# A change to a kernel

A Trainium2 kernel in raw Bass. Each change is traced through the code before it is run; then its result is given, and at the end why.

## The inputs

From the reference program:

~~~python
kernel_name = 'mk_dlrm_tower_d1_rec_r8_1f33e9'
~~~

The reference program's inputs, by name, type and shape:

~~~text
dense_ctx: float32 [512, 16]
ids: int32 [512, 32]
tbl_0: float32 [1250, 16]
tbl_1: float32 [1250, 16]
tbl_2: float32 [1250, 16]
tbl_3: float32 [125000, 16]
tbl_4: float32 [1000, 16]
tbl_5: float32 [125000, 16]
tbl_6: float32 [1000, 16]
tbl_7: float32 [1000, 16]
tbl_8: float32 [1250, 16]
tbl_9: float32 [1000, 16]
tbl_10: float32 [1000, 16]
tbl_11: float32 [125000, 16]
tbl_12: float32 [12500, 16]
tbl_13: float32 [125000, 16]
tbl_14: float32 [1000, 16]
tbl_15: float32 [1000, 16]
tbl_16: float32 [12500, 16]
tbl_17: float32 [1250, 16]
tbl_18: float32 [1250, 16]
tbl_19: float32 [1250, 16]
tbl_20: float32 [1000, 16]
tbl_21: float32 [12500, 16]
tbl_22: float32 [12500, 16]
tbl_23: float32 [1250, 16]
tbl_24: float32 [125000, 16]
tbl_25: float32 [12500, 16]
tbl_26: float32 [125000, 16]
tbl_27: float32 [1250, 16]
tbl_28: float32 [1250, 16]
tbl_29: float32 [12500, 16]
tbl_30: float32 [1250, 16]
tbl_31: float32 [1250, 16]
W_top1: float32 [208, 512]
b_top1: float32 [512]
W_top2: float32 [512, 256]
b_top2: float32 [256]
W_top3: float32 [256, 1]
L0_rec_W0: float32 [32, 32, 64]
L0_rec_W1: float32 [32, 64, 64]
L0_rec_W2: float32 [32, 64, 64]
~~~

## The kernel

This version passes the check below. Parts that the changes do not touch are left out, as marked.

~~~python
from contextlib import ExitStack
import concourse.bass as bass
from concourse import mybir
F32 = mybir.dt.float32
I32 = mybir.dt.int32
ALU = mybir.AluOpType
ACT = mybir.ActivationFunctionType
AX_X = mybir.AxisListType.X
P = 128
BATCH, FIELDS, DIM, HID = 512, 32, 16, 64
CHUNK = 32
N = CHUNK * DIM
PAIR = 2 * N
PAIRS = BATCH // (2 * CHUNK)
STREAMS = 2
MREP = 4
HROWS = P // MREP
TILES = FIELDS // MREP
HHALF = HID // HROWS
L0TILES = FIELDS // 2 // MREP
# ... lines 21 to 28 stand in the diff
HALVES = [b for b, block in enumerate(BLOCKS) if block[2] == N]
def stream(b):
    return BLOCKS[b][0] % STREAMS
def by_field(b):
    return int(BLOCKS[b][0] >= NARROW_PAIRS)
def scratch_copies(b):
    return 1 if b in DIRECT or by_field(b) else 2
def blocks_before(b):
    return [a for a in range(b) if BLOCKS[a][0] == BLOCKS[b][0] - STREAMS]
def turn(b):
    return sum(1 for a in range(b) if stream(a) == stream(b))
BEGUN = [(0, 0), (1, 0), (0, 1), (2, 0), (0, 2), (1, 1), (0, 3), (1, 2), (2, 1), (2, 2), (1, 3), (0, 4), (0, 5),
# ... lines 41 to 46 stand in the diff
HALF = [(2, 0), (1, 2), (2, 2), (1, 3), (2, 4), (1, 7), (2, 7)]
POOL_TILES = {(1, 0): 0, (2, 0): 0, (1, 1): 1, (2, 1): 0, (1, 2): 0, (2, 2): 0, (1, 3): 0, (2, 3): 3, (1, 4): 1,
    (1, 5): 5, (2, 4): 3, (2, 5): 4, (1, 6): 4, (1, 7): 3, (2, 6): 4, (2, 7): 5, (1, 8): 6, (1, 9): 4, (2, 8): 3,
    (2, 9): 6}
FIRST_GATHERS = 21
# ... lines 52 to 66 left out
VTILES = 9
WARMING = 0
PRING = 4
FRING = 3
RRING = 3
GRING = 4
IN_FLIGHT = 3
# ... lines 74 to 80 stand in the diff
DIRECT_FACTORS = [(OWN, 0), (1, 2), (3, ACROSS)]
def fields_order(b):
    return range(TILES) if not POOL_TILES[(1, b)] else [0, 1, 6, 2, 3, 7, 4, 5]
def first_factor(step):
    held = {0: lambda b: len(DIRECT_FACTORS) if b in DIRECT else HHALF if b in BURST else 1}
    return sum(held.get(layer, lambda b: HHALF)(b) for layer, b in BEGUN[:BEGUN.index(step)])
def apart(step):
    return step[0] == 0 and step[1] in BURST and first_factor(step) % FRING == FRING - 1
def vector_units(step):
    layer, b = step
    if layer == 0:
# ... lines 92 to 103 left out
def pool_units(step):
    layer, b = step
# ... lines 106 to 122 left out
def vector_program():
    program = []
    for step in BEGUN:
        mine = [(step, u) for u in range(len(vector_units(step)))]
        if step in INSIDE:
# ... lines 128 to 133 left out
def tensor_program():
    program = []
    for step in BEGUN:
        mine = [(step, who, u) for who, u in tensor_units(step)]
        if step in INSIDE:
            at = program.index((BEGUN[BEGUN.index(step) - 1], "v", INSIDE[step]))
            program[at:at] = mine
        else:
            program += mine
    for step, g in FACTORS:
        if (step in SPREAD or step in HALF or burst(step)) and g == 1:
            continue
        if step in SPREAD or step in HALF or spread_from_gathered(step) or burst(step):
            turns = range(L0TILES) if burst(step) else [L0TILES - 1]
            for t in turns:
                after = turn_after(step, t) if burst(step) else spread_after(step, g)
                made = VECTOR[after - 1]
                at = program.index((made[0], "v", made[1])) + 1 if after else 0
                while program[at][1] in ("spread", "wave", "turn"):
                    at += 1
# ... lines 154 to 159 stand in the diff
    return program
VECTOR = vector_program()
def vectors_to(step):
    return max(i for i, (of, _) in enumerate(VECTOR) if of == step) + 1
def source(step):
# ... lines 165 to 169 left out
def factor_entries(step, u):
    g, t, _ = vector_units(step)[u]
    if burst(step):
        return [(step, 0), (step, 1)]
    if spread_from_gathered(step):
# ... lines 175 to 187 stand in the diff
    return max(spread_free(step), VECTOR.index((step, 0)) - TURN_LEAD + t * TURN_STEP)
def spread_after(step, g):
    if spread_from_gathered(step):
        return max(factor_free((step, g)), max(0, VECTOR.index((step, 0)) - 2))
    if step in HALF:
        return max(factor_free((step, 0)), min(vectors_to(source(step)) + 1, VECTOR.index((step, 0))))
    return max(spread_free(step), min(vectors_to(source(step)) + 1, VECTOR.index((step, 0))))
TENSOR = tensor_program()
ORDER = sorted(BEGUN, key=lambda step: max(i for i, (of, who, u) in enumerate(TENSOR) if of == step and who != "join"))
POOLS = [(step, u) for step in BEGUN for u in range(len(pool_units(step)))]
POOLS_USED = [(step, u) for step, who, u in TENSOR if who == "p"]
assert VECTOR == [(step, u) for step, who, u in TENSOR if who == "v"]
assert sorted(POOLS) == sorted(POOLS_USED)
def pools_to(step):
    return max([i + 1 for i, (of, _) in enumerate(POOLS) if of == step], default=0)
def pools_used_to(step):
    return max([i + 1 for i, (of, _) in enumerate(POOLS_USED) if of == step], default=0)
# ... lines 205 to 208 left out
def places():
    at, out = 0, []
    for step, u in VECTOR:
# ... lines 212 to 214 left out
        over = [j for j, (first, tiles, _) in enumerate(out) if first < at + nt and at < first + tiles]
# ... lines 216 to 219 left out
PLANE = [entry for entry in POOLS if entry[0][0]]
PRODUCT_USED = [POOLS_USED.index(entry) + 1 for entry in PLANE]
COLUMNS = [0]
for _step, _u in VECTOR:
    COLUMNS.append(COLUMNS[-1] + vector_units(_step)[_u][2] * BLOCKS[_step[1]][2])
def sum_places():
    places, due = {}, list(ORDER)
    for i in range(len(VECTOR)):
        while due and vectors_to(due[0]) <= i + 1 and COLUMNS[i + 1] - COLUMNS[vectors_to(due[0])] >= 6 * PAIR:
# ... lines 229 to 234 stand in the diff
    for step in BEGUN:
        if step in PAIRED:
            due.append((COLUMNS[vectors_to(step)] + RELU_LAG, "fold", step, 0))
        due.append((COLUMNS[vectors_to(step)] + (JOIN_LAG if step in PAIRED else 0) + RELU_LAG, "relu", step, 0))
        for g in range(HHALF if step[0] else 0 if burst(step) else 1):
            free = COLUMNS[factor_free((step, g))]
            if spread_from_gathered(step):
                due.append((COLUMNS[spread_after(step, 0)], "own", step, 0))
            elif step in SPREAD:
                if step in COPIED and g == 1:
                    due.append((COLUMNS[spread_after(step, g)] + SPREAD_LAG, "copy", step, g))
            elif step[0]:
                if step not in HALF or g == 1:
                    due.append((max(free, COLUMNS[vectors_to(source(step))] + RELAY_LAG), "put", step, g))
            else:
                first = COLUMNS[VECTOR.index((step, 0))]
                due.append((max(free, first - OWN_LEAD), "put", step, g))
    relus = [item for item in due if item[1] in ("fold", "relu")]
    puts, late = sorted((item for item in due if item not in relus), key=lambda item: FACTORS.index(item[2:])), 0
# ... lines 254 to 260 stand in the diff
assert [step for what, step, g in SCALAR if what == "relu"] == ORDER
assert [step for what, step, g in SCALAR if what == "copy"] == COPIED
def cin_dlrm(nc, table, ids, first_row, unit, pairs, turned, across, w0a, w0b, w0c, w1, w2, wt1, bt1, wt2,
             bt2, wt3, wt1_dense, dense, out):
    with ExitStack() as ctx:
        def sb(name, shape, dt=F32):
            return ctx.enter_context(nc.sbuf_tensor(name, shape, dt))
        def ps(name, shape):
            return ctx.enter_context(nc.psum_tensor(name, shape, F32))
        def sem(name):
            return ctx.enter_context(nc.semaphore(name))
        fields_dram = [nc.dram_tensor(f"fields{b}", (2 * FIELDS, block[2]), F32).ap()
                       for b, block in enumerate(BLOCKS)]
        ids_sb = sb("ids_sb", [P, PAIRS * GATHERS], I32)
        first_sb = sb("first_sb", [P, 2], I32)
        index = sb("index", [P, PAIRS * GATHERS], I32)
        gathered = sb("gathered", [P, GRING, GATHERS, DIM])
        own = [sb(f"own{s}", [P, PAIR]) for s in range(STREAMS)]
        rotated = sb("rotated", [P, L0TILES, PAIR])
        opposite = [sb(f"opposite{s}", [P, PAIR // QUART]) for s in range(STREAMS)]
        fields = [sb(f"fields_sb{s}", [P, TILES, PAIR]) for s in range(STREAMS)]
        hidden = [sb(f"hidden{s}", [P, HHALF, PAIR]) for s in range(STREAMS)]
        relu_out = [sb(f"relu_out{n}", [P, N]) for n in range(RRING)]
        vz = sb("vz", [P, VTILES, PAIR])
        pz = sb("pz", [P, PRING, PAIR])
        oz = sb("oz", [P, PAIR // QUART])
        unit_sb = sb("unit_sb", [P, P])
        pairs_sb = sb("pairs_sb", [P, HID])
        folds = sb("folds", [P, N])
        turned_sb = sb("turned_sb", [P, L0TILES, P])
        across_sb = sb("across_sb", [P, P])
        w0c_sb = sb("w0c_sb", [P, 2, QUART, HID])
        w_sb = [sb("w0_sb", [P, L0TILES, HID]),
                sb("w1_sb", [P, HHALF * TILES, HID]), sb("w2_sb", [P, HHALF * TILES, HID])]
        feats = [sb(f"feats{layer}", [P, PAIRS, CHUNK]) for layer in range(3)]
        wt1_sb = sb("wt1_sb", [P, F_TOP1])[:, :]
# ... lines 297 to 304 stand in the diff
        w0a_sb = vz[:, 0, 0:L0TILES * HID]
# ... lines 306 to 312 stand in the diff
        ids_in = sem("ids_in")
        index_ready = sem("index_ready")
        rows_in = [sem(f"rows_in{b}") for b in range(len(BLOCKS))]
        scratch_in = [[sem(f"scratch_in{b}_{c}") for c in range(scratch_copies(b))] for b in range(len(BLOCKS))]
        own_in = [sem(f"own_in{s}") for s in range(STREAMS)]
        rotated_in = [sem(f"rotated_in{t}") for t in range(L0TILES)]
        opposite_in = [sem(f"opposite_in{s}") for s in range(STREAMS)]
        fields_in = [[sem(f"fields_in{s}_{t}") for t in range(TILES)] for s in range(STREAMS)]
        w0_in, w0_ready, w1_in, w2_in = sem("w0_in"), sem("w0_ready"), sem("w1_in"), sem("w2_in")
        unit_in = sem("unit_in")
        wave_done, own_copied = sem("wave_done"), sem("own_copied")
        top_in, stack01_in = sem("top_in"), sem("stack01_in")
        factor_put, factor_spread, hidden_copied = sem("factor_put"), sem("factor_spread"), sem("hidden_copied")
        vz_ready, vz_used = sem("vz_ready"), sem("vz_used")
        pz_ready, pz_used = sem("pz_ready"), sem("pz_used")
        folded, joined = sem("folded"), sem("joined")
        relu_done, sums_done = sem("relu_done"), sem("sums_done")
        relayed = {(step, g): sem(f"relayed{step[0]}_{step[1]}_{g}") for step in BEGUN
                   if step[0] and step not in SPREAD for g in range(HHALF) if g or step not in HALF}
# ... lines 332 to 337 stand in the diff
            return factor[FACTORS.index((step, g)) % FRING][:, :, 0:half]
        def acc_of(step, ab):
            return acc[ab * HID:(ab + 1) * HID, ORDER.index(step) % 2, 0:BLOCKS[step[1]][2] // 2]
        def relu_of(step):
            return relu_out[ORDER.index(step) % RRING][:, 0:BLOCKS[step[1]][2] // 2]
# ... lines 343 to 345 left out
        def slot_of(step, held):
            g = next(e for e, of in enumerate(DIRECT_FACTORS) if held in of)
            half = BLOCKS[step[1]][2] // 2
            at = DIRECT_FACTORS[g].index(held) * half
            return factor[FACTORS.index((step, g)) % FRING][:, :, at:at + half]
        def burst_banks(step):
            a, b = (FACTORS.index((step, g)) % FRING for g in range(2))
            return factors[:, 2 * a:2 * a + 4, :] if b == a + 1 else factors[:, :, :]
        def burst_bank(step, q):
            return factors[:, 2 * sorted(FACTORS.index((step, g)) % FRING for g in range(2))[q // 2] + q % 2, :]
        def quarter_rows(b):
            pair, _, _, first, rows = BLOCKS[b]
            return gathered[:, pair % GRING, first:first + rows, :].rearrange("p b d -> p (b d)")
# ... lines 359 to 365 left out
            return b not in DIRECT and b - 1 not in DIRECT and BLOCKS[b - 1][0] == BLOCKS[b][0]
        def relayed_halves(step):
            return [1] if step in HALF else range(HHALF)
        def pools_read(step):
# ... lines 370 to 380 stand in the diff
            sp.dma_start(ids_sb[:, :], ids).then_inc(ids_in, 16)
            sp.dma_start(first_sb[:, :], first_row).then_inc(ids_in, 16)
            sp.dma_start(unit_sb[:, :], unit).then_inc(unit_in, 16)
            sp.dma_start(turned_sb[:, :, :], turned).then_inc(unit_in, 16)
# ... lines 385 to 391 left out
            sp.dma_start(wt3_sb[:, :], wt3).then_inc(top_in, 16)
            sp.dma_start(bt1_sb[:, :], bt1).then_inc(top_in, 16)
            sp.dma_start(bt2_sb[:, :], bt2).then_inc(top_in, 16)
            def scratch(b):
                pair, _, _, first, rows = BLOCKS[b]
                sp.wait_ge(rows_in[b], 16 * rows)
# ... lines 398 to 409 left out
            def layer0_operands(b):
# ... lines 411 to 413 left out
                for a in blocks_before(b):
                    sp.wait_ge(vz_ready, vectors_to((0, a)))
# ... lines 416 to 433 left out
                if b - 1 not in DIRECT + BURST:
                    sp.wait_ge(vz_ready, vectors_to((0, b - 1)))
# ... lines 436 to 443 left out
            def field_tiles(b):
                _, col, cols, _, _ = BLOCKS[b]
                span, s = fields_dram[b], stream(b)
                for a in blocks_before(b):
                    sp.wait_ge(vz_ready, vectors_to((2, a)))
# ... lines 449 to 453 left out
                for k, t in enumerate(order):
                    each = bass.AP(span.tensor, span.offset + MREP * t * cols,
                                   [[0, HROWS], [cols, MREP], [1, cols]])
                    if b in HALVES and stream(b - 1) == s:
                        sp.wait_ge(fields_in[s][t], landed(b - 1))
                    if k >= flying:
                        sp.wait_ge(fields_in[s][order[k - flying]], landed(b))
                    sp.dma_start(fields[s][:, t, col:col + cols], each).then_inc(fields_in[s][t], 16)
            def top_weights():
# ... lines 463 to 491 stand in the diff
                pair, j = divmod(i, GATHERS)
                b, first = next((b, first) for b, (of, _, _, first, rows) in enumerate(BLOCKS)
                                if of == pair and first <= j < first + rows)
                pool.wait_ge(rows_in[b], 16 * (j - first + 1))
            def gather(i):
                pair, j = divmod(i, GATHERS)
                b = next(b for b, (of, _, _, first, rows) in enumerate(BLOCKS)
                         if of == pair and first <= j < first + rows)
                if j == 0 and pair >= GRING:
                    before = max(a for a in range(len(BLOCKS)) if BLOCKS[a][0] == pair - GRING)
                    for a in range(before):
                        if BLOCKS[a][0] == pair - GRING:
                            pool.wait_ge(vz_ready, vectors_to((0, a)))
# ... lines 505 to 509 left out
                    if before in DIRECT + BURST:
                        pool.wait_ge(vz_ready, vectors_to((0, before)))
# ... lines 512 to 522 left out
                nc.gpsimd.indirect_dma_start(
                    gathered[:, pair % GRING, j, :], None, table,
                    bass.IndirectOffsetOnAxis(ap=index[:, i:i + 1], axis=0)).then_inc(rows_in[b], 16)
# ... lines 526 to 571 left out
        def _(dve):
# ... lines 573 to 575 left out
            def product(i):
                step, u = VECTOR[i]
                layer, b = step
# ... lines 579 to 603 left out
                nc.vector.tensor_tensor(vz[:, at:at + nt, 0:cols].rearrange("p t (a n) -> p t a n", n=half),
                                        src[:, t:t + nt, col:col + cols].rearrange("p t (a n) -> p t a n", n=half),
                                        factor_of(step, g)[:, None, :, :].broadcast_to([P, nt, 2, half]),
                                        ALU.mult).then_inc(vz_ready, 1)
            def direct_product(step, t, nt, at):
# ... lines 609 to 611 left out
                if t == ACROSS:
                    nc.vector.tensor_tensor(vz[:, at, 0:quarter], quarter_rows(step[1]),
                                            slot_of(step, t)[:, 0, 0:quarter], ALU.mult).then_inc(vz_ready, 1)
# ... lines 615 to 617 left out
                if nt == 1:
                    nc.vector.tensor_tensor(vz[:, at, 0:cols].rearrange("p (a n) -> p a n", n=half), whole,
                                            slot_of(step, t), ALU.mult).then_inc(vz_ready, 1)
                    return
                both = factor[FACTORS.index((step, 1)) % FRING][:, :, :].rearrange("p a (t n) -> p t a n", t=2)
                nc.vector.tensor_tensor(vz[:, at:at + nt, 0:cols].rearrange("p t (a n) -> p t a n", n=half),
                                        whole[:, None, :, :].broadcast_to([P, nt, 2, half]), both,
                                        ALU.mult).then_inc(vz_ready, 1)
            def burst_product(step, t, nt, at):
# ... lines 627 to 631 left out
                made = vz[:, at:at + nt, 0:cols]
                if apart(step):
                    by = burst_banks(step).rearrange("p (a q) x -> p a q x", q=2)[:, ::2, :, t * quarter:(t + 1) * quarter]
                    nc.vector.tensor_tensor(made.rearrange("p t (a q x) -> p (t a) q x", a=2, q=2),
                                            whole.rearrange("p (a q x) -> p a q x", a=2, q=2), by,
                                            ALU.mult).then_inc(vz_ready, 1)
                    return
                by = burst_banks(step)[:, :, t * quarter:(t + nt) * quarter].rearrange("p q (t x) -> p t q x", t=nt)
                nc.vector.tensor_tensor(made.rearrange("p t (q x) -> p t q x", q=QUART),
                                        whole.rearrange("p (q x) -> p q x", q=QUART)[:, None, :, :]
                                        .broadcast_to([P, nt, QUART, quarter]), by,
                                        ALU.mult).then_inc(vz_ready, 1)
            def dim_sums(step):
                layer, b = step
                pair, col, cols, _, _ = BLOCKS[b]
                first, count = col // DIM // 2, cols // DIM // 2
                dve.wait_ge(relu_done, ORDER.index(step) + 1)
                nc.vector.tensor_reduce(feats[layer][:, pair, first:first + count],
                                        relu_of(step).rearrange("p (b d) -> p b d", d=DIM),
                                        op=ALU.add, axis=AX_X).then_inc(sums_done, 1)
            for i in range(len(VECTOR)):
                product(i)
                for done in SUMS_AFTER.get(i, []):
                    dim_sums(done)
            for done in SUMS_LAST:
                dim_sums(done)
# ... lines 658 to 670 stand in the diff
                _, col, cols, _, _ = BLOCKS[step[1]]
# ... lines 672 to 677 stand in the diff
                else:
                    act.wait_ge(relayed[step, g], 32)
                    src = hidden_of(step, g)
                nc.scalar.activation(factor_of(step, g), src.rearrange("p (a n) -> p a n", a=2),
                                     ACT.Copy).then_inc(factor_put, 1)
            def copy_own(step):
                _, col, cols, _, _ = BLOCKS[step[1]]
                act.wait_ge(factor_spread, SPREADS.index((step, 0)) + 1)
                nc.scalar.activation(own[stream(step[1])][:, col:col + cols].rearrange("p (a n) -> p a n", a=2),
                                     slot_of(step, OWN), ACT.Copy).then_inc(own_copied, 1)
            def copy_hidden(step, g):
# ... lines 689 to 691 left out
                nc.scalar.activation(hidden_of(step, g).rearrange("p (a n) -> p a n", a=2), factor_of(step, g),
                                     ACT.Copy).then_inc(hidden_copied, 1)
# ... lines 694 to 697 left out
            def fold(step):
# ... lines 699 to 702 left out
                nc.scalar.activation(folds[:, :], acc[:, ORDER.index(step) % 2, :], ACT.Copy).then_inc(folded, 1)
            def relu(step):
# ... lines 705 to 709 left out
                if n >= RRING:
                    layer, b = before = ORDER[n - RRING]
                    act.wait_ge(sums_done, n - RRING + 1)
                    if (layer + 1, b) in SPREAD or (layer + 1, b) in HALF:
                        act.wait_ge(factor_spread, SPREADS.index(((layer + 1, b), 0)) + 1)
                    if layer < 2 and (layer + 1, b) not in SPREAD:
                        for g in relayed_halves((layer + 1, b)):
                            act.wait_ge(relayed[(layer + 1, b), g], 32)
                half = BLOCKS[step[1]][2] // 2
                nc.scalar.activation(relu_of(step), acc[:, n % 2, 0:half], ACT.Relu).then_inc(relu_done, 1)
            def relay(step):
                _, col, cols, _, _ = BLOCKS[step[1]]
                s = stream(step[1])
                act.wait_ge(relu_done, ORDER.index(step) + 1)
                if pools_read((step[0] + 1, step[1])):
                    act.wait_ge(pz_ready, pools_read((step[0] + 1, step[1])))
                for g in relayed_halves((step[0] + 1, step[1])):
                    for ab in range(2):
                        row, at = ab * HID + g * HROWS, col + ab * cols // 2
# ... lines 729 to 736 stand in the diff
                elif what == "copy":
                    copy_hidden(step, g)
                elif what == "fold":
                    fold(step)
                else:
                    relu(step)
                    if step[0] < 2 and (step[0] + 1, step[1]) not in SPREAD:
                        relay(step)
# ... lines 745 to 751 stand in the diff
                nc.scalar.activation(top2[:, m, half_batch(h)], top2_bank(m, h),
                                     ACT.Relu, bias=bt2_sb[:, m:m + 1]).then_inc(top2_done[m][h], 1)
        @block.tensor
        def _(pe):
# ... lines 756 to 761 stand in the diff
                for g in range(1 if step in HALF else HHALF):
                    for ab in range(2):
                        row = ab * HID + g * HROWS
                        last = nc.tensor.matmul(factor_of(step, g)[:, ab, :], unit_sb[row:row + HROWS, :],
                                                relu_of(before)[row:row + HROWS, :], start=True, stop=True)
                last.then_inc(factor_spread, 1)
            def turn_rows(step, t):
                b = step[1]
                rows, quarter = quarter_rows(b), BLOCKS[b][2] // QUART
                if t == 0:
                    pe.wait_ge(rows_in[b], 16 * BLOCKS[b][4])
                    if spread_free(step):
                        pe.wait_ge(vz_ready, spread_free(step))
                for q in range(QUART):
                    row = slice(q * FIELDS, (q + 1) * FIELDS)
                    last = nc.tensor.matmul(burst_bank(step, q)[:, t * quarter:(t + 1) * quarter],
                                            turned_sb[row, t, :], rows[row, :], start=True, stop=True)
                if t == L0TILES - 1:
                    last.then_inc(factor_spread, 1)
            def spread_gathered(step, g, wave):
                b = step[1]
                rows, quarter = quarter_rows(b), BLOCKS[b][2] // QUART
                if wave:
                    pe.wait_ge(wave_done, WAVES.index((step, g)) + 1)
                else:
                    pe.wait_ge(rows_in[b], 16 * BLOCKS[b][4])
                    if factor_free((step, g)):
                        pe.wait_ge(vz_ready, factor_free((step, g)))
                for held in DIRECT_FACTORS[g]:
                    if held == ACROSS:
                        continue
                    for ab in range(2):
                        q = 2 * ab + wave
                        row = slice(q * FIELDS, (q + 1) * FIELDS)
                        by = unit_sb[row, :] if held == OWN else turned_sb[row, held, :]
                        last = nc.tensor.matmul(slot_of(step, held)[:, ab, wave * quarter:(wave + 1) * quarter],
                                                by, rows[row, :], start=True, stop=True)
                if wave and ACROSS in DIRECT_FACTORS[g]:
                    last = nc.tensor.matmul(slot_of(step, ACROSS)[:, 0, 0:quarter], across_sb[:, :], rows,
                                            start=True, stop=True)
                last.then_inc(factor_spread if wave else wave_done, 1)
            def contract(step, who, u, start, stop):
                layer, b = step
                cols = BLOCKS[b][2]
                half, quarter = cols // 2, cols // QUART
                if start and ORDER.index(step) >= 2:
                    pe.wait_ge(relu_done, ORDER.index(step) - 1)
                if who == "v":
                    g, t, nt = vector_units(step)[u]
                    i = VECTOR.index((step, u))
                    pe.wait_ge(vz_ready, i + 1)
# ... lines 813 to 820 left out
                if layer == 0 and t == L0TILES:
                    pieces = []
                    for q in (0, 2, 1, 3):
                        part = slice(q % 2 * quarter, (q % 2 + 1) * quarter)
                        last = nc.tensor.matmul(acc_of(step, q // 2)[:, part], w0c_sb[:, by_field(b), q, :], quarters,
                                                start=False, stop=q % 2 == 1)
                for j, (kt, z) in enumerate(pieces):
                    if step in PAIRED:
                        side = tiles_of(step).index(kt)
                        last = nc.tensor.matmul(acc[side % 2 * HID:(side % 2 + 1) * HID, ORDER.index(step) % 2, 0:cols],
# ... lines 831 to 833 left out
                    for ab in range(2):
                        last = nc.tensor.matmul(acc_of(step, ab), w_sb[layer][:, kt, :],
                                                z[:, ab * half:(ab + 1) * half],
                                                start=start and j == 0, stop=stop and j == len(pieces) - 1)
                last.then_inc(vz_used if who == "v" else pz_used, 1)
            def tiles_of(step):
                out = []
                for of, who, u in TENSOR:
                    if of == step and who == "v":
                        g, t, nt = vector_units(step)[u]
                        out += [g * TILES + t + j for j in range(nt)]
                    elif of == step and who == "p":
                        g, t = pool_units(step)[u]
                        out.append(g * TILES + t)
                return out
            def join(step):
                half = BLOCKS[step[1]][2] // 2
                pe.wait_ge(folded, JOINED.index(step) + 1)
                for ab in range(2):
# ... lines 853 to 867 stand in the diff
            for _ in range(WARMING):
                nc.tensor.matmul(acc[:, 1, 0:P], unit_sb[:, :], unit_sb[:, :], start=True, stop=True)
            pe.wait_ge(w0_ready, 1)
            pe.wait_ge(w1_in, 16)
            pe.wait_ge(w2_in, 16)
            for at, (step, who, u) in enumerate(TENSOR):
                if who == "wave" or who == "spread" and spread_from_gathered(step):
                    spread_gathered(step, u, 0 if who == "wave" else 1)
                elif who == "turn":
                    turn_rows(step, u)
                elif who == "spread" and burst(step):
                    turn_rows(step, L0TILES - 1)
                elif who == "spread":
# ... lines 881 to 886 stand in the diff
            pe.wait_ge(top_in, TOP_LOADS)
            pe.wait_ge(stack01_in, 64)
            pe.wait_ge(vz_ready, len(VECTOR))
            for m in range(F_TOP1 // P):
                row = slice(m * HROWS, (m + 1) * HROWS)
                nc.tensor.matmul(top1_bank(m), wt1_dense_sb[row, :], dense_sb[row, :], start=True, stop=False)
            top1_first(0)
            top1_first(1)
            pe.wait_ge(sums_done, len(ORDER))
            for ab in range(2):
                top1_half(ab, ab).then_inc(top1_wave, 1)
            top1_first(2)
            pe.wait_ge(top1_wave, 2)
            for ab in range(2):
                top1_half(1 - ab, ab).then_inc(top1_ps, 1)
            top1_first(3)
            for ab in range(2):
                top1_half(2 + ab, ab).then_inc(top1_wave, 1)
# ... lines 905 to 907 left out
            for ab in range(2):
                top1_half(3 - ab, ab).then_inc(top1_ps, 1)
# ... lines 910 to 915 left out
            top2_part(0, 0, 2)
            pe.wait_ge(top1_done[3], 1)
            top2_part(0, 0, 3).then_inc(top2_ps, 1)
            for h in range(2):
# ... lines 920 to 930 stand in the diff
    import numpy as np
    import concourse.bacc as bacc
    from concourse.bass_utils import run_bass_kernel_spmd
    tables = [inputs[f"tbl_{f}"] for f in range(FIELDS)]
    first = np.cumsum([0] + [t.shape[0] for t in tables[:-1]])
    table = np.concatenate([np.asarray(t) for t in tables], axis=0)
    ids = np.array(inputs["ids"]).reshape(PAIRS, QUART, GATHERS, FIELDS)
    for pair in {BLOCKS[b][0] for b in HALVES}:
        ids[pair] = (ids[pair].reshape(2, 2, 2, GATHERS // 2, FIELDS).transpose(0, 2, 1, 3, 4)
                     .reshape(ids[pair].shape))
    ids = np.concatenate([ids[:NARROW_PAIRS].transpose(1, 3, 0, 2).reshape(P, NARROW_PAIRS * GATHERS),
                          ids[NARROW_PAIRS:].transpose(3, 1, 0, 2).reshape(P, (PAIRS - NARROW_PAIRS) * GATHERS)],
                         axis=1)
    first_row = np.stack([np.tile(first.astype(np.int32), QUART), np.repeat(first.astype(np.int32), QUART)], axis=1)
    w0 = np.asarray(inputs["L0_rec_W0"])
    w0a = np.zeros((FIELDS, MREP, L0TILES, HID), w0.dtype)
# ... lines 947 to 952 left out
    w0c = np.zeros((QUART, FIELDS, 2, QUART, HID), w0.dtype)
    for i in range(QUART):
        w0c[i, :, 0, i] = w0[h, (h + FIELDS // 2) % FIELDS]
        w0c.reshape(FIELDS, QUART, 2, QUART, HID)[:, i, 1, i] = w0[h, (h + FIELDS // 2) % FIELDS]
    unit = np.zeros((HHALF * 2, HROWS, HROWS, MREP), np.float32)
    unit[:, np.arange(HROWS), np.arange(HROWS)] = 1
    turned = np.zeros((QUART, FIELDS, L0TILES, FIELDS, MREP), np.float32)
    across = np.zeros((QUART, FIELDS, QUART, FIELDS), np.float32)
# ... lines 961 to 963 left out
        across[i, (h + FIELDS // 2) % FIELDS, i, h] = 1
    def upper(w):
        w = np.asarray(w).reshape(TILES, MREP, HHALF, HROWS, HID).transpose(3, 1, 2, 0, 4)
        return np.ascontiguousarray(w.reshape(P, HHALF * TILES, HID))
# ... lines 968 to 975 stand in the diff
        "table": table, "ids": ids, "first_row": first_row, "unit": unit.reshape(P, P),
        "pairs": np.tile(np.eye(HID, dtype=np.float32), (2, 1)),
        "turned": turned.reshape(P, L0TILES, P), "across": across.reshape(P, P),
        "w0a": w0a.reshape(P, -1), "w0b": w0b.reshape(P, -1),
        "w0c": w0c.reshape(P, 2, QUART, HID),
        "w1": upper(inputs["L0_rec_W1"]), "w2": upper(inputs["L0_rec_W2"]),
        "wt1": np.asarray(inputs["W_top1"]), "bt1": columns(inputs["b_top1"], F_TOP1 // P),
        "wt2": np.asarray(inputs["W_top2"]), "bt2": columns(inputs["b_top2"], F_TOP2 // P),
        "wt3": columns(inputs["W_top3"], F_TOP2 // P),
        "wt1_dense": wt1_dense.reshape(P, P), "dense": dense.reshape(P, BATCH),
    }
    nc = bacc.Bacc("TRN2", target_bir_lowering=False, num_devices=1)
    arrays = {f"in_{k}": np.ascontiguousarray(v) for k, v in arrays.items()}
    args = [nc.dram_tensor(k, v.shape, mybir.dt.from_np(v.dtype), kind="ExternalInput").ap()
            for k, v in arrays.items()]
    out = nc.dram_tensor("out_y", (BATCH, 1), F32, kind="ExternalOutput").ap()
# ... lines 992 to 994 left out
~~~

## The check

Each version is built for the chip and then run in the instruction-level simulator with its race detector on. The run must end, and the outputs must be finite and agree with the reference within bounds. A version can fail by a data race, a semaphore race, a deadlock, NaN or inf, wrong values, a read of memory that it has not written, or a refusal by the build. The simulator fills memory that was never written with NaN and refuses most reads of bytes that still belong to an earlier tile. The race detector takes semaphore waits and drains, with what follows from them, as order. Queue order serves between TensorE's matmuls and transposes, except in the row-tile case below; on another engine it does not order a compute instruction's write after an earlier compute instruction's read, whatever the distance. It also counts as data races, when nothing orders them, two engines on one PSUM bank and 32-partition quadrant, reads included; two matmuls from different row tiles of one tiling mode into one bank and quadrant; and two Pool instructions in which different Q7 cores both read or both write the same 16 partitions, the cores being counted from each operand's start partition. A wait on an engine's compute instruction covers its earlier compute instructions. Most reads of SBUF or PSUM bytes last written under another tensor's name are refused, padding included.

## Change 1, to the kernel above

~~~diff
--- before.py
+++ after.py
@@ -21,8 +21,12 @@
 QUART = 4
 GATHERS = 2 * CHUNK // QUART
 F_TOP1, F_TOP2 = 512, 256
-TOP_LOADS = 9 * 16
+TOP_LOADS = 11 * 16
 NARROW_PAIRS = 2
+EARLY_PAIRS = 2
+EARLY = 2 * EARLY_PAIRS * CHUNK
+LATE_HALF = (PAIRS - EARLY_PAIRS) * CHUNK
+LATE = 2 * LATE_HALF
 BLOCKS = [(pair, half * N, N, half * GATHERS // 2, GATHERS // 2) for pair in range(NARROW_PAIRS) for half in range(2)]
 BLOCKS += [(pair, 0, PAIR, 0, GATHERS) for pair in range(NARROW_PAIRS, PAIRS)]
 LAST = len(BLOCKS) - 1
@@ -41,6 +45,10 @@
     (2, 3), (1, 4), (1, 5), (2, 4), (0, 6), (2, 5), (0, 7), (1, 6), (1, 7), (0, 8), (2, 6), (2, 7), (0, 9), (1,
     8), (1, 9), (2, 8), (2, 9)]
 INSIDE = {}
+TOP_STEP = (1, 5)
+TOP_AT = (1, 1, 2, 2, 4, 5, 7)
+TOP_ITEMS = [("top1", m) for m in range(F_TOP1 // P)] + [("top2", m) for m in range(F_TOP2 // P)] + [("y", 0)]
+TOP_FACTOR = (("top", 0), 0)
 DIRECT = (0,)
 BURST = (1, 2, 3)
 SPREAD = [(1, 0), (2, 3), (1, 4), (1, 5), (1, 9)]
@@ -74,7 +82,7 @@
 IN_FLIGHT_DIRECT = 3
 LOADS = [('scratch', 0), ('fields', 0), ('scratch', 1), ('operands', 1), ('fields', 1), ('scratch', 2),
     ('operands', 2), ('scratch', 3), ('operands', 3), ('fields', 2), ('scratch', 4), ('operands', 4), ('fields',
-    3), ('scratch', 5), ('operands', 5), ('fields', 4), ('fields', 5), ('weights', 0), ('scratch', 6), ('operands', 6),
+    3), ('scratch', 5), ('operands', 5), ('fields', 4), ('fields', 5), ('weights', 0), ('scratch', 6), ('operands', 6), ('early', 0),
     ('scratch', 7), ('operands', 7), ('fields', 6), ('fields', 7), ('scratch', 8), ('operands', 8), ('scratch',
     9), ('operands', 9), ('fields', 8), ('fields', 9)]
 OWN, ACROSS = -1, L0TILES
@@ -154,6 +162,12 @@
                 program.insert(at, (step, "turn", t) if t < L0TILES - 1 else (step, "spread", g))
             if spread_from_gathered(step):
                 program.insert(at - 1 if step == BEGUN[0] and g == 1 else at, (step, "wave", g))
+    for n, (what, m) in enumerate(TOP_ITEMS):
+        made = VECTOR[top_after(n) - 1]
+        at = program.index((made[0], "v", made[1])) + 1
+        while program[at][1] in ("spread", "top1", "top2"):
+            at += 1
+        program.insert(at, (TOP_FACTOR[0], what, m))
     for step in PAIRED:
         at = max(i for i, item in enumerate(program) if item[0] == step and item[1] in ("v", "p")) + 2
         program.insert(at, (step, "join", 0))
@@ -175,13 +189,18 @@
         g = next(e for e, held in enumerate(DIRECT_FACTORS) if t in held)
     return [(step, g)]
 FACTORS = list(dict.fromkeys(entry for step, u in VECTOR for entry in factor_entries(step, u)))
-FACTOR_USED = [max(i for i, (step, u) in enumerate(VECTOR)
+FACTORS.insert(FACTORS.index((TOP_STEP, 0)), TOP_FACTOR)
+def top_after(n):
+    return VECTOR.index((TOP_STEP, 0)) + TOP_AT[n]
+FACTOR_USED = [VECTOR.index((TOP_STEP, 0)) if entry == TOP_FACTOR else max(i for i, (step, u) in enumerate(VECTOR)
                    if entry in factor_entries(step, u)) + 1
                for entry in FACTORS]
 def factor_free(entry):
     e = FACTORS.index(entry)
     wide = [FACTOR_USED[f] for f in range(e) if FACTORS[f][0] != entry[0] and apart(FACTORS[f][0])]
     return max(wide + [FACTOR_USED[e - FRING] if e >= FRING else 0])
+def behind_top(entry):
+    return FACTORS.index(entry) - FRING == FACTORS.index(TOP_FACTOR)
 def spread_free(step):
     return max(factor_free((step, g)) for g in range(HHALF))
 def turn_after(step, t):
@@ -229,6 +248,7 @@
             places.setdefault(i, []).append(due.pop(0))
     return places, due
 SUMS_AFTER, SUMS_LAST = sum_places()
+TOP_LAG = PAIR
 RELU_LAG, JOIN_LAG, SPREAD_LAG, RELAY_LAG, OWN_LEAD = PAIR, PAIR, PAIR, 9 * PAIR, 2 * PAIR
 def scalar_program():
     due = []
@@ -254,7 +274,8 @@
     for k, (at, *work) in enumerate(puts):
         late = max(late, at)
         puts[k] = (late, *work)
-    due = relus + puts
+    tops = [(COLUMNS[top_after(n)] + TOP_LAG, what, TOP_FACTOR[0], m) for n, (what, m) in enumerate(TOP_ITEMS)]
+    due = relus + puts + tops
     return [work for _, *work in sorted(due, key=lambda item: item[0])]
 SCALAR = scalar_program()
 PUT = [(step, g) for what, step, g in SCALAR if what == "put"]
@@ -297,8 +318,14 @@
         wt1c_sb = sb("wt1c_sb", [P, F_TOP1])[:, :]
         wt1_dense_sb = sb("wt1_dense_sb", [P, P])[:, :]
         wt2_sb = sb("wt2_sb", [P, F_TOP1 // P, F_TOP2])[:, :, :]
-        stack01 = sb("stack01", [P, BATCH])[:, :]
-        dense_sb = sb("dense_sb", [P, BATCH])[:, :]
+        stack01 = sb("stack01", [P, LATE])[:, :]
+        dense_sb = sb("dense_sb", [P, LATE])[:, :]
+        wt1e_sb = sb("wt1e_sb", [HID + DIM, F_TOP1])
+        early01 = sb("early01", [P, EARLY])
+        early2 = sb("early2", [HID + DIM, EARLY])
+        early_top1 = sb("early_top1", [P, F_TOP1 // P, EARLY])
+        early_top2 = sb("early_top2", [P, F_TOP2 // P, EARLY])
+        early_y = sb("early_y", [1, EARLY])
         wt3_sb = sb("wt3_sb", [P, F_TOP2 // P])
         bt1_sb = sb("bt1_sb", [P, F_TOP1 // P])
         bt2_sb = sb("bt2_sb", [P, F_TOP2 // P])
@@ -306,7 +333,7 @@
         w0b_sb = vz[:, 1, 0:L0TILES * HID]
         top1 = vz[:, 0:2, :].rearrange("p a (m n) -> p (a m) n", n=BATCH)
         top2 = vz[:, 2, :].rearrange("p (m n) -> p m n", n=BATCH)
-        y_sb = vz[:, 3, 0:P]
+        y_sb = vz[:, 3, 0:LATE_HALF // 2]
         factors = ps("factor", [P, 2 * FRING, N])
         factor = [factors[:, 2 * n:2 * n + 2, :] for n in range(FRING)]
         acc = ps("acc", [P, 2, N])
@@ -332,6 +359,7 @@
         top1_wave, top1_ps = sem("top1_wave"), sem("top1_ps")
         top1_done = [sem(f"top1_done{m}") for m in range(F_TOP1 // P)]
         top2_ps, top2_done = sem("top2_ps"), [[sem(f"top2_done{m}_{h}") for h in range(2)] for m in range(2)]
+        early_in, early_ps, early_done = sem("early_in"), sem("early_ps"), sem("early_done")
         y_ps, y_done, out_done = sem("y_ps"), sem("y_done"), sem("out_done")
         def factor_of(step, g):
             half = BLOCKS[step[1]][2] // 2
@@ -370,11 +398,13 @@
             return max([pools_to(of) for of in BEGUN[:BEGUN.index(step)]
                         if of[0] and pool_units(of) and stream(of[1]) == stream(step[1])], default=0)
         def half_batch(h):
-            return slice(h * (BATCH // 2), (h + 1) * (BATCH // 2))
+            return slice(h * LATE_HALF, (h + 1) * LATE_HALF)
         def top1_bank(m):
-            return factor[m // 2][:, m % 2, :]
+            return factor[m // 2][:, m % 2, 0:LATE]
         def top2_bank(m, h):
             return acc[:, 1, half_batch(0)] if (m, h) == (1, 1) else factor[2][:, m, half_batch(h)]
+        def early_bank(n):
+            return factor[FACTORS.index(TOP_FACTOR) % FRING][:, n, :]
         block = ctx.enter_context(nc.Block())
         @block.sync
         def _(sp):
@@ -463,29 +493,44 @@
                 sp.dma_start(wt1_sb, wt1[0:2 * HID, :]).then_inc(top_in, 16)
                 for ab in range(2):
                     sp.dma_start(wt1c_sb[ab * HID:(ab + 1) * HID, :], wt1[2 * HID:3 * HID, :]).then_inc(top_in, 16)
-                sp.dma_start(dense_sb, dense).then_inc(top_in, 16)
+                sp.dma_start(dense_sb, dense[:, EARLY:]).then_inc(top_in, 16)
+                sp.dma_start(wt1e_sb[:, :], wt1[2 * HID:, :]).then_inc(top_in, 16)
+                sp.dma_start(early2[HID:HID + DIM, :], dense[0:DIM, 0:EARLY]).then_inc(top_in, 16)
                 sp.dma_start(wt1_dense_sb, wt1_dense).then_inc(top_in, 16)
                 sp.dma_start(wt2_sb, wt2.rearrange("(m p) n -> p m n", p=P)).then_inc(top_in, 16)
+            def early_sums():
+                last = max(b for b, block in enumerate(BLOCKS) if block[0] < EARLY_PAIRS)
+                for layer in range(3):
+                    sp.wait_ge(sums_done, max(ORDER.index((layer, b)) for b in range(last + 1)) + 1)
+                    to, first = (early2, 0) if layer == 2 else (early01, layer * HID)
+                    for ab in range(2):
+                        sp.dma_start(to[first:first + HID, ab * (EARLY // 2):(ab + 1) * (EARLY // 2)],
+                                     feats[layer][ab * HID:(ab + 1) * HID, 0:EARLY_PAIRS, :]
+                                     .rearrange("p c j -> p (c j)")).then_inc(early_in, 16)
             for what, b in LOADS:
                 if what == "weights":
                     top_weights()
+                elif what == "early":
+                    early_sums()
                 elif what == "scratch":
                     scratch(b)
                 elif what == "operands":
                     layer0_operands(b)
                 else:
                     field_tiles(b)
-            half_cols = BATCH // 2
+            sp.wait_ge(early_done, len(TOP_ITEMS))
+            sp.dma_start(out[0:EARLY, :].rearrange("(c a j) o -> o a c j", a=2, j=CHUNK),
+                         early_y[:, :].rearrange("o (a c j) -> o a c j", a=2, j=CHUNK)).then_inc(out_done, 16)
             for layer in range(2):
                 sp.wait_ge(sums_done, ORDER.index((layer, LAST)) + 1)
                 for ab in range(2):
-                    sp.dma_start(stack01[layer * HID:(layer + 1) * HID, ab * half_cols:(ab + 1) * half_cols],
-                                 feats[layer][ab * HID:(ab + 1) * HID, :, :].rearrange("p c j -> p (c j)")) \
+                    sp.dma_start(stack01[layer * HID:(layer + 1) * HID, half_batch(ab)],
+                                 feats[layer][ab * HID:(ab + 1) * HID, EARLY_PAIRS:, :].rearrange("p c j -> p (c j)")) \
                       .then_inc(stack01_in, 16)
             sp.wait_ge(y_done, 1)
-            sp.dma_start(out.rearrange("(h c a j) o -> a h (o c) j", h=2, a=2, j=CHUNK), y_sb[0::HROWS, :]) \
+            sp.dma_start(out[EARLY:, :].rearrange("(h c a j) o -> a h (o c) j", h=2, a=2, j=CHUNK), y_sb[0::HROWS, :]) \
               .then_inc(out_done, 16)
-            sp.wait_ge(out_done, 16)
+            sp.wait_ge(out_done, 32)
         @block.gpsimd
         def _(pool):
             def rows_landed(i):
@@ -658,13 +703,13 @@
             dve.wait_ge(top_in, TOP_LOADS)
             for m in range(1, F_TOP1 // P, 2):
                 dve.wait_ge(top1_ps, m + 1)
-                nc.vector.tensor_scalar(top1[:, m, :], top1_bank(m), bt1_sb[:, m:m + 1], 0.0,
+                nc.vector.tensor_scalar(top1[:, m, 0:LATE], top1_bank(m), bt1_sb[:, m:m + 1], 0.0,
                                         op0=ALU.add, op1=ALU.max).then_inc(top1_done[m], 1)
             dve.wait_ge(top2_ps, 3)
             nc.vector.tensor_scalar(top2[:, 1, half_batch(1)], top2_bank(1, 1), bt2_sb[:, 1:2], 0.0,
                                     op0=ALU.add, op1=ALU.max).then_inc(top2_done[1][1], 1)
             dve.wait_ge(y_ps, 1)
-            nc.vector.tensor_copy(y_sb, acc[:, 0, 0:P]).then_inc(y_done, 1)
+            nc.vector.tensor_copy(y_sb, acc[:, 0, 0:LATE_HALF // 2]).then_inc(y_done, 1)
         @block.scalar
         def _(act):
             def put_factor(step, g):
@@ -672,6 +717,8 @@
                 s = stream(step[1])
                 if factor_free((step, g)):
                     act.wait_ge(vz_ready, factor_free((step, g)))
+                if behind_top((step, g)):
+                    act.wait_ge(early_done, len(TOP_ITEMS))
                 if step[0] == 0:
                     act.wait_ge(own_in[s], operands_in(step[1]))
                     src = own[s][:, col:col + cols]
@@ -729,8 +776,21 @@
                         act.dma_start(hidden[s][:, g, at:at + cols // 2],
                                       relu_of(step)[row:row + HROWS, None, :]
                                       .broadcast_to([HROWS, MREP, cols // 2])).then_inc(relayed[(step[0] + 1, step[1]), g], 16)
+            def early_top(what, m):
+                act.wait_ge(early_ps, TOP_ITEMS.index((what, m)) + 1)
+                if what == "top1":
+                    nc.scalar.activation(early_top1[:, m, :], early_bank(0)[:, m * EARLY:(m + 1) * EARLY],
+                                         ACT.Relu, bias=bt1_sb[:, m:m + 1]).then_inc(early_done, 1)
+                elif what == "top2":
+                    nc.scalar.activation(early_top2[:, m, :], early_bank(1)[:, m * EARLY:(m + 1) * EARLY],
+                                         ACT.Relu, bias=bt2_sb[:, m:m + 1]).then_inc(early_done, 1)
+                else:
+                    nc.scalar.activation(early_y[:, :], early_bank(1)[0:1, 2 * EARLY:3 * EARLY],
+                                         ACT.Copy).then_inc(early_done, 1)
             for what, step, g in SCALAR:
-                if what == "put":
+                if what in ("top1", "top2", "y"):
+                    early_top(what, g)
+                elif what == "put":
                     put_factor(step, g)
                 elif what == "own":
                     copy_own(step)
@@ -745,7 +805,7 @@
             act.wait_ge(top_in, TOP_LOADS)
             for m in range(0, F_TOP1 // P, 2):
                 act.wait_ge(top1_ps, m + 2)
-                nc.scalar.activation(top1[:, m, :], top1_bank(m),
+                nc.scalar.activation(top1[:, m, 0:LATE], top1_bank(m),
                                      ACT.Relu, bias=bt1_sb[:, m:m + 1]).then_inc(top1_done[m], 1)
             for m, h in ((0, 0), (0, 1), (1, 0)):
                 act.wait_ge(top2_ps, m + 1)
@@ -756,6 +816,8 @@
             def spread(step):
                 before = source(step)
                 pe.wait_ge(relu_done, ORDER.index(before) + 1)
+                if any(behind_top((step, g)) for g in range(1 if step in HALF else HHALF)):
+                    pe.wait_ge(early_done, len(TOP_ITEMS))
                 free = factor_free((step, 0)) if step in HALF else spread_free(step)
                 if free:
                     pe.wait_ge(vz_ready, free)
@@ -853,15 +915,37 @@
                     last = nc.tensor.matmul(acc_of(step, ab), pairs_sb[:, :], folds[:, ab * half:(ab + 1) * half],
                                             start=True, stop=True)
                 last.then_inc(joined, 1)
+            def early_top(what, m):
+                if what == "top1":
+                    if m == 0:
+                        pe.wait_ge(top_in, TOP_LOADS)
+                        pe.wait_ge(early_in, 96)
+                        pe.wait_ge(vz_ready, factor_free(TOP_FACTOR))
+                    to = early_bank(0)[:, m * EARLY:(m + 1) * EARLY]
+                    nc.tensor.matmul(to, wt1_sb[:, m * P:(m + 1) * P], early01[:, :], start=True, stop=False)
+                    last = nc.tensor.matmul(to, wt1e_sb[:, m * P:(m + 1) * P], early2[:, :], start=False, stop=True)
+                elif what == "top2":
+                    to = early_bank(1)[:, m * EARLY:(m + 1) * EARLY]
+                    for k in range(F_TOP1 // P):
+                        if m == 0:
+                            pe.wait_ge(early_done, k + 1)
+                        last = nc.tensor.matmul(to, wt2_sb[:, k, m * P:(m + 1) * P], early_top1[:, k, :],
+                                                start=k == 0, stop=k == F_TOP1 // P - 1)
+                else:
+                    for k in range(F_TOP2 // P):
+                        pe.wait_ge(early_done, F_TOP1 // P + k + 1)
+                        last = nc.tensor.matmul(early_bank(1)[0:1, 2 * EARLY:3 * EARLY], wt3_sb[:, k:k + 1],
+                                                early_top2[:, k, :], start=k == 0, stop=k == F_TOP2 // P - 1)
+                last.then_inc(early_ps, 1)
             def top1_first(m):
                 nc.tensor.matmul(top1_bank(m), wt1_sb[:, m * P:(m + 1) * P], stack01, start=False, stop=False)
             def top2_part(m, h, k):
-                to, rows = (factor[2][:, 0, :], top1[:, k, :]) if m == 0 else (top2_bank(1, h), top1[:, k, half_batch(h)])
+                to, rows = (factor[2][:, 0, 0:LATE], top1[:, k, 0:LATE]) if m == 0 else (top2_bank(1, h), top1[:, k, half_batch(h)])
                 return nc.tensor.matmul(to, wt2_sb[:, k, m * P:(m + 1) * P], rows,
                                         start=k == 0, stop=k == F_TOP1 // P - 1)
             def top1_half(m, ab):
                 row = slice(ab * HID, (ab + 1) * HID)
-                sums = feats[2][row, :, :].rearrange("p c j -> p (c j)")
+                sums = feats[2][row, EARLY_PAIRS:, :].rearrange("p c j -> p (c j)")
                 return nc.tensor.matmul(top1_bank(m)[:, half_batch(ab)], wt1c_sb[row, m * P:(m + 1) * P], sums,
                                         start=False, stop=(m + ab) % 2 == 1)
             pe.wait_ge(unit_in, 64)
@@ -881,6 +965,8 @@
                     spread(step)
                 elif who == "join":
                     join(step)
+                elif who in ("top1", "top2", "y"):
+                    early_top(who, u)
                 else:
                     mine = [k for k, item in enumerate(TENSOR) if item[0] == step and item[1] in ("v", "p")]
                     contract(step, who, u, at == mine[0], at == mine[-1])
@@ -920,11 +1006,12 @@
                 top2_part(1, h, 2)
                 top2_part(1, h, 3).then_inc(top2_ps, 1)
             for m in range(F_TOP2 // P):
-                for n in range(BATCH // P):
+                for n in range(4):
                     if n % 2 == 0:
                         pe.wait_ge(top2_done[m][n // 2], 1)
-                    last = nc.tensor.matmul(acc[n * HROWS:n * HROWS + 1, 0, 0:P], wt3_sb[:, m:m + 1],
-                                            top2[:, m, n * P:(n + 1) * P],
+                    part = slice(n * (LATE_HALF // 2), (n + 1) * (LATE_HALF // 2))
+                    last = nc.tensor.matmul(acc[n * HROWS:n * HROWS + 1, 0, 0:LATE_HALF // 2], wt3_sb[:, m:m + 1],
+                                            top2[:, m, part],
                                             start=m == 0, stop=m == F_TOP2 // P - 1)
             last.then_inc(y_ps, 1)
 def kernel(**inputs):
@@ -968,8 +1055,9 @@
     def columns(v, tiles):
         return np.ascontiguousarray(np.asarray(v).reshape(tiles, P).T)
     dense = np.zeros((P // HROWS, HROWS, BATCH), np.float32)
-    dense[:, :DIM] = (np.asarray(inputs["dense_ctx"]).reshape(PAIRS, 2, CHUNK, DIM).transpose(3, 1, 0, 2)
-                      .reshape(DIM, BATCH))
+    ctx = np.asarray(inputs["dense_ctx"]).reshape(PAIRS, 2, CHUNK, DIM).transpose(3, 1, 0, 2)
+    dense[:, :DIM] = np.concatenate([ctx[:, :, :EARLY_PAIRS].reshape(DIM, EARLY), ctx[:, :, EARLY_PAIRS:].reshape(DIM, LATE)],
+                                    axis=1)
     wt1_dense = np.zeros((P // HROWS, HROWS, P), np.float32)
     wt1_dense[:, :DIM] = np.asarray(inputs["W_top1"])[3 * HID:].reshape(DIM, F_TOP1 // P, P).transpose(1, 0, 2)
     arrays = {
~~~

### Trace

1. Hunks, in order.
 - TOP_LOADS becomes 176; EARLY = 128, LATE_HALF = 192, LATE = 384.
 - TOP_STEP (1,5), TOP_AT, seven TOP_ITEMS and TOP_FACTOR are new.
 - LOADS gains ("early", 0) after operands 6.
 - `tensor_program` inserts the seven items into the TensorE list.
 - FACTORS gains TOP_FACTOR before ((1,5),0); FACTOR_USED, `top_after` and `behind_top` follow it.
 - SCALAR gains seven entries.
 - SBUF: stack01 and dense_sb shrink to 384 columns; wt1e_sb, early01, early2, early_top1, early_top2 and early_y are new. y_sb is 96 wide.
 - Semaphores early_in, early_ps and early_done are new. `half_batch` and the top banks use the new widths; `early_bank` is new.
 - SP: loads, `early_sums`, early output, late stack, final wait 32.
 - DVE and ACT tails are narrowed; `put_factor` gains a wait on early_done; ACT gains `early_top`.
 - TensorE: `spread` gains a wait on early_done; `early_top` is new; the tail is narrowed.
 - Host: dense columns are reordered.

2. Counts. The load list gains wt1e_sb and early2 rows 64 to 79, two DMAs of 16, so 9 to 11 loads agrees. `early_sums` issues 3 layers × 2 halves = 6 DMAs, and 6 × 16 = 96 matches `pe.wait_ge(early_in, 96)`. wt1 has 3·64 + 16 = 208 rows, so `wt1[2 * HID:, :]` has 80 rows, matching HID + DIM. The final out_done is two DMAs, 32.

3. Column order. Early columns are (a, c, j): `ab * (EARLY // 2)` plus c·32 + j. The host's `ctx[:, :, :EARLY_PAIRS]` has axes (dim, a, pair, j), the same order, and the early output is written back as `(a c j)`. Late columns are a·192 + c·32 + j, in four parts of 96, where part n = 2a + h; 384 output rows split as h=2, c=3, a=2, j=32. These agree.

4. Space, in bytes per partition.
 - ids_sb and index 1024, gathered 4096, own 8192, rotated 16384, opposite 2048, fields 65536, hidden 16384, relu_out 6144: 119808.
 - vz 36864, pz 16384, oz 1024: 174080.
 - unit 512, pairs 256, folds 2048, turned 2048, across 512, w0c 2048, w_sb 9216, feats 3072: 193792.
 - wt1 2048, wt1c 2048, wt1_dense 512, wt2 4096, stack01 1536, dense 1536: 205568.
 - wt1e 2048, early01 512, early2 512, early_top1 2048, early_top2 1024, early_y 512: 212224.
 - first_sb, wt3, bt1 and bt2 hold 40 bytes, or 128 if each is padded to 32.

 The total is about 212352. The Trainium skill's SBUF page gives about 208 KiB usable, 212992 bytes. It fits, with a few hundred bytes left.

5. Does the "early" load block SP in a cycle by itself? It waits on sums_done up to (2,3). In BEGUN the order is (2,3), (1,4), (1,5), (2,4), (0,6). `sum_places` releases the sums of (2,3) once six PAIRs of later columns are made, which (1,4) begins to supply. Fields 4 and 5 and operands 6 are issued before "early", so (1,4) and (1,5) need nothing behind it in the LOADS order. No cycle arises from SP alone.

6. The factor ring. `FACTORS.insert(FACTORS.index((TOP_STEP, 0)), TOP_FACTOR)`: call the index e. Layer 1 has HHALF = 64 // 32 = 2 groups, and (1,5) gives the Pool engine only 5 tiles, fewer than the 8 of one group, so both groups keep vector tiles.
 - e: TOP
 - e+1: ((1,5),0)
 - e+2: ((1,5),1)
 - e+3: ((2,4),0), the next step in BEGUN

 With FRING = 3, ((2,4),0) shares the slot of TOP, and `behind_top(((2,4),0))` is true. (2,4) stands in HALF, so its group 0 is written by TensorE in `spread`, not by `put_factor`.

7. What does `spread((2,4))` wait for? `pe.wait_ge(early_done, len(TOP_ITEMS))`, that is 7, since `range(1 if step in HALF else HHALF)` includes g = 0. early_done is incremented only by ACT in `early_top`, one per item, each after `act.wait_ge(early_ps, ...)`; early_ps is incremented only by TensorE's `early_top`. So all seven top items must precede this spread in TensorE's list. Do they?

8. Where the spread goes. Let i be `VECTOR.index(((1,5),0))`. INSIDE is empty, so VECTOR appends steps in BEGUN order, and (1,4) ends at i − 1, giving `vectors_to((1,4))` = i. The body of `source` is left out; `spread` reads `relu_of(before)`, and `relu` holds the ring slot of (layer, b) until the spread of `(layer + 1, b)`, which makes the source of (2,4) equal (1,4). The HALF line of `spread_after` gives:
 - factor_free(((2,4),0)) = FACTOR_USED[e] = `VECTOR.index((TOP_STEP, 0))` = i. The `wide` list adds only earlier burst steps, with smaller values.
 - min(i + 1, VECTOR.index(((2,4),0))) = i + 1.

 The maximum is i + 1, so `made = VECTOR[after - 1]` is ((1,5),0), and the spread is inserted directly after TensorE's contraction of that unit.

9. Where the top items go. That loop runs after the FACTORS loop. For n = 0, top_after = i + 1, so made is again ((1,5),0), and `at` starts on the item just behind it, the spread of (2,4). `while program[at][1] in ("spread", "top1", "top2"): at += 1` steps over that spread. The first top1 therefore lands behind it; n = 1 lands behind n = 0. The middle item, n = 3 with TOP_AT 2, goes after VECTOR[i + 1], and the last, n = 6 with TOP_AT 7, after VECTOR[i + 6], both later still. TensorE's list reads: contraction ((1,5),0), spread (2,4), top1 0, top1 1, contraction ((1,5),1), and so on.

10. Run it. TensorE finishes ((1,5),0) and enters `spread((2,4))`. relu_done for (1,4) can arrive. early_done is 0, because no top1 has been issued. The wait for 7 never passes: ACT's `early_top` waits on early_ps ≥ 1, whose matmul sits behind the blocked spread on the same in-order list. The TensorE reordering described by the Trainium skill pulls only LDWEIGHTS ahead; MATMULs stay in program order, so no reordering frees it.

11. Does a later join insertion or pool item move the order? Both insert or append entries without swapping existing ones. The assertion `VECTOR == [...]` looks only at "v" items, so it cannot notice the spread standing first.

12. Other places, briefly. In the ring, the top bank's previous user is three entries back, and `pe.wait_ge(vz_ready, factor_free(TOP_FACTOR))` guards it. The three top2 column ranges in `early_bank(1)` are disjoint, each group runs to its end before the next, and the ACT read of group m = 0 may meet the m = 1 matmuls in the same bank. That last one is a possible bank conflict, but it lies behind the blocked spread and is never reached.

13. Weighing. The circular wait among TensorE's spread of (2,4), early_done and early_ps is certain on every schedule, and it comes before the possible top2 bank conflict. The only unseen support is `source`, which its uses fix. Forecast: the run should stop with TensorE waiting for early_done, a deadlock.

Verdict before the run: it deadlocks (chance of passing: 4 in 100).

### Result

The version deadlocked.

~~~text
DeadlockException: Deadlock detected!
simulate(): machine quiescent with 10 timeline(s) still parked — deadlock:
  Core 0: ACT waits for PE, PE waits for ACT.
  Core 0: ACT is stuck at I-1806 (Activation, kernel.py:782): early_ps (Sem204) is 0 and must be >= 1. PE I-2525 (Matmult, kernel.py:926) would add 1, but comes 5 instructions after I-2518, where PE is stuck; 6 more instructions would add to it.
  Core 0: PE is stuck at I-2518 (EventSemaphore, just before kernel.py:827): early_done (Sem205) is 0 and must be >= 7. ACT I-1806 (Activation, kernel.py:782) would add 1, but ACT is stuck at it; 6 more instructions would add to it.
  Core 0: DVE is stuck at I-1395 (EventSemaphore, just before kernel.py:649): vz_used (Sem162) is 78 and must be >= 79. PE I-2537 (Matmult, kernel.py:897) would add 1, but comes 15 instructions after I-2518, where PE is stuck; 58 more instructions would add to it.
  Core 0: PL is stuck at I-818 (TensorTensor, kernel.py:593): pz_used (Sem164) is 10 and must be >= 11. PE I-2530 (Matmult, kernel.py:897) would add 1, but comes 9 instructions after I-2518, where PE is stuck; 50 more instructions would add to it.
  Core 0: SP is stuck at I-274 (
~~~

## Trying a fix

Steps 7 to 10 found it: PE I-2518 is the wait of `spread((2, 4))` for early_done 7, and I-2525, first to raise early_ps, follows it, so ACT I-1806 stays parked. Step 12's bank conflict is mended with it, in `top1`, `top2` and `y`.

~~~diff
--- before.py
+++ after.py
@@ -47,5 +47,5 @@
 INSIDE = {}
 TOP_STEP = (1, 5)
-TOP_AT = (1, 1, 2, 2, 4, 5, 7)
+TOP_AT = (1, 1, 1, 1, 2, 2, 3)
 TOP_ITEMS = [("top1", m) for m in range(F_TOP1 // P)] + [("top2", m) for m in range(F_TOP2 // P)] + [("y", 0)]
 TOP_FACTOR = (("top", 0), 0)
@@ -166,5 +166,5 @@
         made = VECTOR[top_after(n) - 1]
         at = program.index((made[0], "v", made[1])) + 1
-        while program[at][1] in ("spread", "top1", "top2"):
+        while program[at][1] in ("top1", "top2"):
             at += 1
         program.insert(at, (TOP_FACTOR[0], what, m))
@@ -210,5 +210,6 @@
         return max(factor_free((step, g)), max(0, VECTOR.index((step, 0)) - 2))
     if step in HALF:
-        return max(factor_free((step, 0)), min(vectors_to(source(step)) + 1, VECTOR.index((step, 0))))
+        return max(factor_free((step, 0)), min(vectors_to(source(step)) + 1, VECTOR.index((step, 0))),
+                   top_after(len(TOP_ITEMS) - 1) if behind_top((step, 0)) else 0)
     return max(spread_free(step), min(vectors_to(source(step)) + 1, VECTOR.index((step, 0))))
 TENSOR = tensor_program()
@@ -778,5 +779,5 @@
                                       .broadcast_to([HROWS, MREP, cols // 2])).then_inc(relayed[(step[0] + 1, step[1]), g], 16)
             def early_top(what, m):
-                act.wait_ge(early_ps, TOP_ITEMS.index((what, m)) + 1)
+                act.wait_ge(early_ps, max(n for n, item in enumerate(TOP_ITEMS) if item[0] == what) + 1)
                 if what == "top1":
                     nc.scalar.activation(early_top1[:, m, :], early_bank(0)[:, m * EARLY:(m + 1) * EARLY],
@@ -934,5 +935,5 @@
                 else:
                     for k in range(F_TOP2 // P):
-                        pe.wait_ge(early_done, F_TOP1 // P + k + 1)
+                        pe.wait_ge(early_done, F_TOP1 // P + F_TOP2 // P)
                         last = nc.tensor.matmul(early_bank(1)[0:1, 2 * EARLY:3 * EARLY], wt3_sb[:, k:k + 1],
                                                 early_top2[:, k, :], start=k == 0, stop=k == F_TOP2 // P - 1)
~~~

All seven items now precede the spread, which follows the third unit of (1,5). Its 11 vector tiles likely form four units, so (2,4) has not begun. ACT reads a bank only after that layer's matmuls end, and y starts after both top2 reads, closing the bank conflict. The earlier items may meet an unseen ordering in left-out lines; the closed chain outweighs that. Chance of passing: 74 in 100.

The patched version passed the check.

The run confirms that the patched version builds, ends and agrees with the reference; it was not run on a chip. The patch cures the circle by order. The bank waits follow from the code, but no run tested those two hunks alone. The four units of (1,5) remain a guess at left-out lines. It gives up the spacing of the items and top1's item-by-item overlap.

## Why change 1 failed

A wait is sound in an in-order list only if no work that its needed increments depend on, directly or through another engine, stands behind it in that list. That comes from the code and from the skill's account of TensorE: only LDWEIGHTS may move ahead, while MATMULs keep program order. Before the change a ring slot was freed by vz_ready, which DVE raises from products placed earlier. A chip would hang too (not run).

The second fault, read from the code and shown by no run, has its own rule: two engines may not touch one PSUM bank and quadrant unordered, even in disjoint columns, so an ACT read needs order against the next item's matmuls.

The trace in hindsight. The forecast was right, by the right cause. Steps 8 to 10 decided it: equal anchors and the spread inserted first.

Step 9's "top1 0, top1 1, contraction ((1,5),1)" omits a Pool contraction: the message puts I-2530 (pz_used) before I-2537 (vz_used). Step 12's "three top2 column ranges" is false: `F_TOP2 // P` is 2, and the third is y. Both are harmless.

Step 12's bank doubt was left unmet by the failing run. It also covers top1, whose m = 0 read meets m = 1 writes, and y, which waits only for 5 at k = 0. The patched version closes it: ACT waits for the last item of its kind, and y waits for 6 first.

Step 6 leaned on left-out `vector_units` and `pool_units`, so step 13's "The only unseen support is `source`" is false; the message bears out the order all the same.

To carry over. When a change inserts work into a generated in-order program and makes a later ring user wait for it, compute both insertion anchors, resolve ties by hand, and check that the later user is placed behind all the inserted work that its wait depends on.
